# A change to a kernel

A Trainium2 kernel in raw Bass. Each change is traced through the code before it is run; then its result is given, and at the end why.

## The inputs

From the reference program:

~~~python
kernel_name = 'mk_prb_d1_jaxref_r8_a59249'
_drawn_inputs = setup_inputs
def setup_inputs(seed: int=0):
    np.random.seed(seed)
    _w = jnp.asarray
    def _L0_attn_setup():
        import jax, jax.numpy as jnp
        import numpy as np
        B, S, HID = (2, 256, 128)
        H, DH = (16, 64)
        RAMP = 32
        NEG = -1000000000.0
        def _split_heads(x):
            b, s, _ = x.shape
            return x.reshape(b, s, H, DH).transpose(0, 2, 1, 3)
        key = jax.random.key(seed)
        ks = jax.random.split(key, 6)
        sc = 1.0 / np.sqrt(HID)
        return {'query': jax.random.normal(ks[0], (B, S, HID), dtype=jnp.float32), 'Wq': jax.random.normal(ks[1], (HID, H * DH), dtype=jnp.float32) * sc, 'Wk': jax.random.normal(ks[2], (HID, H * DH), dtype=jnp.float32) * sc, 'Wv': jax.random.normal(ks[3], (HID, H * DH), dtype=jnp.float32) * sc, 'Wo': jax.random.normal(ks[4], (H * DH, HID), dtype=jnp.float32) * sc, 'span_val': jax.random.uniform(ks[5], (1, H, 1, 1), dtype=jnp.float32, minval=0.0, maxval=0.2)}
    _L0_attn_in = _L0_attn_setup()
    def _L0_ffn_setup():
        import jax, jax.numpy as jnp
        import numpy as np
        B, S, D_IN, D_OUT = (16, 512, 128, 128)
        ACT_BITS = 8
        QB = float(2 ** (ACT_BITS - 1) - 1)
        key = jax.random.key(seed)
        k1, k2, k3 = jax.random.split(key, 3)
        x = jax.random.normal(k1, (B, S, D_IN), dtype=jnp.float32)
        ternary_weight = jax.random.randint(k2, (D_OUT, D_IN), 0, 3, dtype=jnp.int32)
        bias = jax.random.normal(k3, (D_OUT,), dtype=jnp.float32)
        act_scale = (jnp.max(jnp.abs(x)) / QB).astype(jnp.float32)
        return {'x': x, 'ternary_weight': ternary_weight, 'bias': bias, 'act_scale': act_scale}
    _L0_ffn_in = _L0_ffn_setup()
    _d = {'L0_attn_query': _L0_attn_in['query'], 'L0_attn_Wq': _L0_attn_in['Wq'], 'L0_attn_Wk': _L0_attn_in['Wk'], 'L0_attn_Wv': _L0_attn_in['Wv'], 'L0_attn_Wo': _L0_attn_in['Wo'], 'L0_attn_span_val': _L0_attn_in['span_val'], 'L0_ffn_ternary_weight': _L0_ffn_in['ternary_weight'], 'L0_ffn_bias': _L0_ffn_in['bias'], 'L0_ffn_act_scale': _L0_ffn_in['act_scale']}
    _x0 = _d['L0_attn_query']
    _d['L0_attn_query'] = jax.random.normal(jax.random.fold_in(jax.random.key(seed), 1), (4, 1024, 128), dtype=_x0.dtype)
    del _x0
    return _d
def setup_inputs(seed=0):
    import zlib
    import numpy as np
    out = dict(_drawn_inputs(seed))
    spreads = {}
    factors = {'L0_attn_Wq': 8.0, 'L0_attn_Wk': 8.0, 'L0_attn_span_val': 64.0}
    for name, (base, spread) in spreads.items():
        noise = np.random.default_rng([zlib.crc32(name.encode()), seed]).standard_normal(out[name].shape)
        drawn = base * np.exp(spread * noise) if base else spread * noise
        out[name] = jnp.asarray(drawn.astype(out[name].dtype))
    for name, factor in factors.items():
        out[name] = (out[name] * factor).astype(out[name].dtype)
    return out
~~~

## The kernel

This version passes the check below. Parts that the changes do not touch are left out, as marked.

~~~python
from contextlib import ExitStack
import concourse.bass as bass
from concourse import mybir
ALU = mybir.AluOpType
ACT = mybir.ActivationFunctionType
AX = mybir.AxisListType.X
F32 = mybir.dt.float32
F32R = mybir.dt.float32r
I32 = mybir.dt.int32
U32 = mybir.dt.uint32
P = 128
HALF = 512
RAMP = 32
EPS_LN = 1e-5
EPS_SUM = 1e-8
ACT_QB = 127.0
ROUND = 12582912.0
FLT_MAX = 3.4028234663852886e38
MASKED = -1e30
N_PAIRS = 32
PAIRS_OF_BATCH = 8
PE_PLAN = ("T Q+ K+ S0 S1 S2 M0+ S3 M1+ M2+ M3+ G11- D1- V+ S4 M4+ S5 S6 M5+ S7 M6+ Y1- X W M7+ "
           "D0 G3 M8+ S8 M9+ S9 M10+ M11+ G7 Y0 S10 S11")
ACT_PLAN = "Qhi+ Khi+ E0 E1 E2 E3 ln1- ex1- E4 E5 E6 E7 ln0 ex0 X E8 E9 Z E10 E11"
DVE_PLAN = ("Tc Qlo+ Klo+ R0+ R1+ R2+ R3+ t1- Vs+ u1- R4+ o1- R5+ R6+ Ya1- Z q X W R7+ t0 R8+ u0 "
            "R9+ o0 R10+ R11+ Rc+ Ya0")
POOL_PLAN = "L0 L1 L2 A0 A1 A2 L3 A3 A4 A5 L8 L9 A6 A7 A8 L10 L11 A9 A10 A11 B"
SP_PLAN = "mrow kext+ store-"
TILES = [(0, kb) for kb in range(4)] + [(1, kb) for kb in range(8)]
NT = len(TILES)
MAX_UNITS = ([(j, 0, 128 * (j + 1)) for j in range(4)] + [(j, 0, 512) for j in range(4, 8)]
             + [(j, 512, 128 * (j - 3)) for j in range(4, 8)])
NM = len(MAX_UNITS)
GROUP_OF = {"G3": range(0, 4), "G7": range(4, 8), "G11": range(8, 12)}
def happens(name, i):
    if name == "X":
        return i % PAIRS_OF_BATCH == PAIRS_OF_BATCH - 2 and i < N_PAIRS - PAIRS_OF_BATCH
    if name == "W":
        return i == 1
    if name == "q":
        return i % PAIRS_OF_BATCH < PAIRS_OF_BATCH - 1
    if name == "Z":
        return i < 7
    if name == "B":
        return i in (5, 7, 9)
    if name == "store":
        return i % PAIRS_OF_BATCH == PAIRS_OF_BATCH - 1
    return True
def walk(plan):
    for i in range(-1, N_PAIRS + 1):
        for word in plan.split():
            name = word.rstrip("+-")
            pair = i + (1 if word[-1] == "+" else -1 if word[-1] == "-" else 0)
            if 0 <= pair < N_PAIRS and happens(name, pair):
                yield name, pair
IN_RING = [("X", -2)] + [u for u in walk(PE_PLAN) if u[0][0] in "TQKSMDVYXW"]
PLACE = {u: n for n, u in enumerate(IN_RING)}
NSLOT = 3
def batch_of_turn(i):
    return i // PAIRS_OF_BATCH + 1
def first_col(t):
    c, kb = TILES[t]
    return max(0, kb - 4 * c) * P
def is_diag(t):
    c, kb = TILES[t]
    return kb >= 4 * c
DIAG_UPTO = [sum(is_diag(u) for u in range(t + 1)) for t in range(NT)]
NDIAG = DIAG_UPTO[-1]
def attention_ffn(nc, x_dram, wq_dram, wk_dram, wv_dram, wo_dram, span_dram, tern_dram, bias_dram,
                  scale_dram, out_dram):
    B, S, D = x_dram.shape
    H = span_dram.shape[1]
    DH = wq_dram.shape[1] // H
    NPB = H // 2
    KB = S // P
    HB = HALF // P
    NB = B * KB
    assert D == P and DH == 64 and S == 2 * HALF and B * NPB == N_PAIRS and NPB == PAIRS_OF_BATCH
    ctx = ExitStack()
    with ctx:
        def sb(name, shape, dt=F32):
            return ctx.enter_context(nc.sbuf_tensor(name, shape, dt))
        def sem(name):
            return ctx.enter_context(nc.semaphore(name))
        x_sb = sb("x_sb", [P, NB, D])
        xn_sb = sb("xn_sb", [P, NB * P])
        x1 = sb("x1", [P, S], F32R)
        x2 = sb("x2", [P, S], F32R)
        xf = sb("xf", [P, S])
# ... lines 90 to 102 left out
        v_sb = [sb(f"v_{p}", [P, KB, 2, DH]) for p in range(2)]
        NPROB = 8
        prob = [sb(f"prob_{n}", [P, 2, HALF]) for n in range(NPROB)]
        psumd = [sb(f"psumd_{c}", [P, 2, HALF]) for c in range(2)]
        lnden = sb("lnden", [P, HALF])
        r0 = [sb(f"r0_{c}", [P, HALF]) for c in range(2)]
        rden = sb("rden", [P, HALF])
        o_sb = [sb(f"o_{c}", [P, HALF]) for c in range(2)]
        rowmax = [sb(f"rowmax{p}", [P, P]) for p in range(2)]
        rowmax2 = [sb(f"rowmax2_{p}", [P, 2, HB]) for p in range(2)]
        maxrow = sb("maxrow", [2 * KB, P], F32R)
        causal = sb("causal", [P, HALF])
        ident = sb("ident", [P, P])
        ones = sb("ones", [P, DH])
# ... lines 117 to 123 left out
        tern = sb("tern", [P, P])
        ternT = sb("ternT", [P, P])
# ... lines 126 to 134 left out
        rstd = sb("rstd", [P, NB])
        tmp = sb("tmp", [P, NB])
        ring = ctx.enter_context(nc.psum_tensor("ring", [P, NSLOT, 2, HALF], F32))
        pv = ctx.enter_context(nc.psum_tensor("pv", [P, 2, HALF], F32))
        x_landed = [sem(f"x_landed{b}") for b in range(B)]
        small_landed = sem("small_landed")
        span_landed = sem("span_landed")
# ... lines 142 to 157 left out
        xn_done = sem("xn_done")
        dve_step = sem("dve_step")
        tern_done = sem("tern_done")
        ternT_done = sem("ternT_done")
        fq_step = sem("fq_step")
        turned_ready = sem("turned_ready")
        x1_done = sem("x1_done")
        x2_done = sem("x2_done")
        xf_done = sem("xf_done")
# ... lines 167 to 175 left out
        maxrow_done = sem("maxrow_done")
# ... lines 177 to 184 left out
        lnden_done = sem("lnden_done")
        r0_done = sem("r0_done")
        newton_done = sem("newton_done")
        rden_done = sem("rden_done")
        o_done = sem("o_done")
# ... lines 190 to 192 left out
        ternT_ready = sem("ternT_ready")
        apart = sem("apart")
        block = ctx.enter_context(nc.Block())
        NCONST = 4
        FQ_STEPS = 7
        def slot(name, i):
            return PLACE[name, i] % NSLOT
        def tiles_upto(i, t):
            return i * NT + t + 1
        def halves_upto(i, c):
            return i * 2 + c + 1
        def wait_apart(engine, sem, value):
            engine.wait_ge(sem, value)
            engine.sem_inc(apart, 1)
        @block.sync
        def _(sp):
            def load_input(b):
                sp.dma_start(x_sb[:, b * KB:(b + 1) * KB, :],
                             x_dram[b, :, :].rearrange("(n p) d -> p n d", p=P)).then_inc(x_landed[b], 16)
            load_input(0)
            for n, w in enumerate((wq_dram, wk_dram)):
                sp.dma_start(w_raw[n][:, 0:P], w[:, 0:P]).then_inc(w_first_landed, 16)
            sp.dma_start(wv[:, :], wv_dram[:, :]).then_inc(wv_landed, 16)
            for n, w in enumerate((wq_dram, wk_dram)):
                sp.dma_start(w_raw[n][:, P:H * DH], w[:, P:H * DH]).then_inc(w_rest_landed, 16)
            for b in range(1, B):
                load_input(b)
            sp.dma_start(wo[:, :, :], wo_dram.rearrange("(n p) d -> p n d", p=P)).then_inc(wo_landed, 16)
            def place_key_weights(i, p):
                if i >= 2:
                    sp.wait_ge(exp_done, tiles_upto(i - 2, NT - 1))
                else:
                    sp.wait_ge(lnw_split, 2)
                    sp.wait_ge(ext_done, 4 * (i + 1))
                for h in range(2):
                    head = (i % NPB) * 2 + h
                    sp.dma_start(kext[p][h * DH + 1:h * DH + 3, :].bitcast(F32),
                                 lnw[head:head + 1, :, :].bitcast(F32)).then_inc(kext_landed[p], 16)
            def place_maxrow(i, p):
                if i >= 2:
                    sp.wait_ge(exp_done, tiles_upto(i - 2, NT - 1))
                sp.wait_ge(maxrow_done, i + 1)
                for h in range(2):
                    sp.dma_start(mrow[p][h * DH:h * DH + 1, :].bitcast(F32),
                                 maxrow[h * KB:(h + 1) * KB, :].bitcast(F32)).then_inc(mrow_landed[p], 16)
            def store(b, n0, n1):
                sp.dma_start(out_dram[b, n0 * P:n1 * P, :].rearrange("(n p) d -> p n d", p=P),
                             x_sb[:, b * KB + n0:b * KB + n1, :]).then_inc(out_stored, 16)
            for name, i in walk(SP_PLAN):
                if name == "mrow":
                    place_maxrow(i, i % 2)
                elif name == "kext":
                    place_key_weights(i, i % 2)
                else:
                    b = i // NPB
                    sp.wait_ge(y_added, halves_upto(i, 0))
                    store(b, 0, HB)
                    sp.wait_ge(y_added, halves_upto(i, 1))
                    store(b, HB, KB)
            sp.wait_ge(out_stored, 16 * 2 * B)
# ... lines 253 to 266 left out
            def split_weights(n, cols, landed, value):
                pool.wait_ge(landed, value)
                g.tensor_scalar(w1[n][:, cols], w_raw[n][:, cols], 1.0, None, ALU.mult).then_inc(w_hi_done, 1)
            def rest_of_weights(n, cols, count):
                pool.wait_ge(w_hi_done, count)
                g.tensor_tensor(w2[n][:, cols], w_raw[n][:, cols], w1[n][:, cols].bitcast(F32), ALU.subtract
                                ).then_inc(w_lo_done, 1)
# ... lines 274 to 299 left out
            def add_bias(b):
                pool.wait_ge(small_landed, 48)
                pool.wait_ge(xn_done, KB * (b + 1))
                rows = x_sb[:, b * KB:(b + 1) * KB, :]
                g.tensor_tensor(rows, rows, bias_b[:, :].unsqueeze(1).to_broadcast([P, KB, P]), ALU.add
                                ).then_inc(bias_added, 1)
            add_bias(0)
            def select(i, t):
                lo = first_col(t)
                pool.wait_ge(exp_done, tiles_upto(i, t))
                d = prob[(i * NT + t) % NPROB][:, :, lo:lo + P]
                g.affine_select(out=d, in_=d, compare_op=ALU.is_ge, fill=0.0, base=0,
                                pattern=[[0, 2], [1, P]], channel_multiplier=-1).then_inc(sel_done, 1)
# ... lines 313 to 343 left out
        def _(act):
# ... lines 345 to 348 left out
            for dst, src in ((bias_b[:, :], bias_dram.unsqueeze(0).to_broadcast([P, P])),
                             (scale_b[:, :], scale_dram.to_broadcast([P, 1])),
                             (tern_i[:, :], tern_dram[:, :])):
                act.dma_start(dst, src).then_inc(small_landed, 16)
            a.preload_act_table_set("natural_log_exp_and_others")
            def rstd_start(group, blocks):
                act.wait_ge(var_done, group)
                a.activation(lnv[:, blocks], vpe[:, blocks], ACT.Ln).then_inc(lnv_done, 1)
                act.wait_ge(lnv_done, group)
                a.activation(rs0[:, blocks], lnv[:, blocks], ACT.Exp, scale=-0.5).then_inc(rs0_done, 1)
            def turned(i):
                b = batch_of_turn(i)
                s = slot("X", i)
                if b > 0:
                    act.wait_ge(v_ready, b * NPB)
                    act.wait_ge(fq_step, (b - 1) * FQ_STEPS + 1)
                for c in range(2):
                    cols = slice(c * HALF, (c + 1) * HALF)
                    act.wait_ge(turned_ready, 2 * b + c + 1)
                    a.activation(x1[:, cols], ring[:, s, c, :], ACT.Copy).then_inc(x1_done, 1)
                    a.activation(xf[:, cols], ring[:, s, c, :], ACT.Copy).then_inc(xf_done, 1)
            def high_parts(i, p, name):
                s = slot(name, i)
                act.wait_ge(qk_ready, 2 * i + "QK".index(name) + 1)
                dst = (q1 if name == "Q" else k1)[p]
                a.activation(dst[:, :], ring[:, s, :, :].rearrange("p c n -> p (c n)"), ACT.Copy
                             ).then_inc(hi_done, 1)
            def exps(i, t):
                lo = first_col(t)
                n = i * NT + t
                act.wait_ge(scores_ready, tiles_upto(i, t))
                if n >= NPROB:
                    act.wait_ge(pv_done, n - NPROB + 1)
                    act.wait_ge(acc_done, n - NPROB + 1)
                a.activation(prob[n % NPROB][:, :, lo:HALF], ring[:, slot(f"S{t}", i), :, lo:HALF], ACT.Exp,
                             scale=1.0 / DH).then_inc(exp_done, 1)
            def logarithms(i, c):
                act.wait_ge(den_ready, halves_upto(i, c))
                a.activation(lnden[:, :], ring[:, slot(f"D{c}", i), c, :], ACT.Ln).then_inc(lnden_done, 1)
            def inverses(i, c):
                act.wait_ge(lnden_done, halves_upto(i, c))
                a.activation(r0[c][:, :], lnden[:, :], ACT.Exp, scale=-1.0).then_inc(r0_done, 1)
            rstd_start(1, slice(0, KB))
            turned(-2)
            act.wait_ge(wgt_done, 1)
            a.activation(fq[0:H, :], fq[0:H, :], ACT.Ln).then_inc(lnw_done, 1)
            for name, i in walk(ACT_PLAN):
                if name in ("Qhi", "Khi"):
# ... lines 397 to 400 left out
                    logarithms(i, int(name[2:]))
                elif name[:2] == "ex":
                    inverses(i, int(name[2:]))
                elif name == "X":
                    turned(i)
                elif i == 2:
                    rstd_start(2, slice(KB, NB))
        @block.vector
        def _(dve):
            v = nc.vector
            steps = [0]
            def then(ins):
                steps[0] += 1
                ins.then_inc(dve_step, 1)
                dve.wait_ge(dve_step, steps[0])
            def statistics(b):
                dve.wait_ge(x_landed[b], 16)
                for n in range(b * KB, (b + 1) * KB):
                    last = v.bn_stats(stats[:, n, :], x_sb[:, n, :])
                then(last)
            def variances(n0, n1):
                for n in range(n0, n1):
                    last = v.bn_aggr(mv[:, n, :], stats[:, n, :])
                then(last)
                v.tensor_scalar(vpe[:, n0:n1], mv[:, n0:n1, 1], EPS_LN, None, ALU.add).then_inc(var_done, 1)
            def rstd_finish(group, bl):
                dve.wait_ge(rs0_done, group)
                then(v.tensor_tensor(tmp[:, bl], rs0[:, bl], rs0[:, bl], ALU.mult))
                then(v.tensor_tensor(tmp[:, bl], tmp[:, bl], vpe[:, bl], ALU.mult))
                then(v.tensor_scalar(tmp[:, bl], tmp[:, bl], -0.5, 1.5, ALU.mult, ALU.add))
                then(v.tensor_tensor(rstd[:, bl], rs0[:, bl], tmp[:, bl], ALU.mult))
            def normalise(b):
                for n in range(b * KB, (b + 1) * KB):
                    v.tensor_scalar(xn_sb[:, n * P:(n + 1) * P], x_sb[:, n, :], mv[:, n, 0:1],
                                    rstd[:, n:n + 1], ALU.subtract, ALU.mult).then_inc(xn_done, 1)
            def turned(i):
                b = batch_of_turn(i)
                s = slot("X", i)
                for c in range(2):
                    cols = slice(c * HALF, (c + 1) * HALF)
                    dve.wait_ge(xf_done, 2 * b + c + 1)
                    v.tensor_tensor(x2[:, cols], ring[:, s, c, :], x1[:, cols].bitcast(F32), ALU.subtract
                                    ).then_inc(x2_done, 1)
            def quantisation_scale():
                dve.wait_ge(small_landed, 48)
                then(v.tensor_scalar(sc[:, 0:1], scale_b[:, :], 1e-5, None, ALU.max))
                v.memset(big[:, 0:1], 1e4)
                v.memset(big[:, 1:2], -1e4)
                v.memset(sc[:, 2:3], 0.0)
                v.memset(sc[:, 3:4], 1.0)
                then(v.tensor_scalar(sc[:, 4:5].bitcast(U32), scale_b[:, :], FLT_MAX, None, ALU.is_le))
                v.copy_predicated(sc[:, 2:3], sc[:, 4:5].bitcast(U32), sc[:, 0:1])
                then(v.copy_predicated(sc[:, 3:4], sc[:, 4:5].bitcast(U32), sc[:, 0:1]))
                then(v.reciprocal(sc[:, 5:6], sc[:, 3:4]))
                v.tensor_scalar(tern[:, :], tern_i[:, :], -1.0, None, ALU.add).then_inc(tern_done, 1)
            def quantise(b, step):
                over = xn_sb[:, b * S:(b + 1) * S].bitcast(U32)
                if b or step > 1:
                    dve.wait_ge(fq_step, b * FQ_STEPS + (step - 1))
                else:
                    dve.wait_ge(lnw_split, 2)
                if step == 1:
                    ins = v.tensor_scalar(fq[:, :], xf[:, :], sc[:, 5:6], ACT_QB, ALU.mult, ALU.min)
                elif step == 2:
                    ins = v.tensor_scalar(fq[:, :], fq[:, :], -ACT_QB, ROUND, ALU.max, ALU.add)
                elif step == 3:
                    ins = v.tensor_scalar(fq[:, :], fq[:, :], -ROUND, sc[:, 2:3], ALU.add, ALU.mult)
                elif step == 4:
                    ins = v.tensor_scalar(over, fq[:, :], FLT_MAX, None, ALU.is_gt)
                elif step == 5:
                    ins = v.copy_predicated(fq[:, :], over, big[:, 0:1].to_broadcast([P, S]))
                elif step == 6:
                    ins = v.tensor_scalar(over, fq[:, :], -FLT_MAX, None, ALU.is_lt)
                else:
                    ins = v.copy_predicated(fq[:, :], over, big[:, 1:2].to_broadcast([P, S]))
                ins.then_inc(fq_step, 1)
            def layer_norm_rest(step):
                if step == 0:
                    quantisation_scale()
                if step < 3:
                    statistics(step + 1)
                if step == 2:
                    variances(KB, NB)
                elif step == 3:
                    rstd_finish(2, slice(KB, NB))
                elif step > 3:
                    normalise(step - 3)
            def low_parts(i, p, name):
                s = slot(name, i)
                hi, lo = (q1, q2) if name == "Q" else (k1, k2)
                dve.wait_ge(hi_done, 2 * i + "QK".index(name) + 1)
                v.tensor_tensor(lo[p][:, :], ring[:, s, :, :].rearrange("p c n -> p (c n)"),
                                hi[p][:, :].bitcast(F32), ALU.subtract).then_inc(low_done, 1)
            def weighted_values(i, p):
                s = slot("V", i)
                dve.wait_ge(v_ready, i + 1)
                if i >= 2:
                    dve.wait_ge(pv_done, tiles_upto(i - 2, NT - 1))
                v.tensor_tensor(v_sb[p][:, :, :, :],
                                ring[:, s, :, :].rearrange("p c (k h d) -> p (c k) h d", k=HB, h=2),
                                vtab[:, i % NPB, :, :].unsqueeze(3).to_broadcast([P, KB, 2, DH]),
                                ALU.mult).then_inc(v_done, 1)
# ... lines 503 to 516 left out
            def combine_maxima(i, p):
                dve.wait_ge(max_read, (i + 1) * NM)
                late = rowmax[p][:, 0:2 * KB].rearrange("p (h j) -> p h j", h=2)[:, :, HB:KB]
                v.tensor_tensor(late, late, rowmax2[p][:, :, :], ALU.max).then_inc(rowmax_done, 1)
            def maxima_out(i):
                dve.wait_ge(maxrow_ready, i + 1)
                if i > 0:
                    dve.wait_ge(mrow_landed[1 - i % 2], 32 * ((i + 1) // 2))
                v.tensor_copy(maxrow[:, :], ring[0:2 * KB, slot("T", i), 0, 0:P]).then_inc(maxrow_done, 1)
            def newton_first(i, c):
                den = ring[:, slot(f"D{c}", i), c, :]
                dve.wait_ge(r0_done, halves_upto(i, c))
                v.tensor_tensor(den, den, r0[c][:, :], ALU.mult).then_inc(newton_done, 1)
            def newton_second(i, c):
                den = ring[:, slot(f"D{c}", i), c, :]
                dve.wait_ge(newton_done, halves_upto(i, c))
                v.scalar_tensor_tensor(out=rden[:, :], in0=den, scalar=2.0, in1=r0[c][:, :],
                                       op0=ALU.subtract, op1=ALU.mult).then_inc(rden_done, 1)
            def normalise_values(i, c):
                dve.wait_ge(rden_done, halves_upto(i, c))
                dve.wait_ge(pv_done, tiles_upto(i, HB - 1 if c == 0 else NT - 1))
                v.scalar_tensor_tensor(out=o_sb[c][:, :], in0=pv[:, c, :], scalar=-1.0, in1=rden[:, :],
                                       op0=ALU.mult, op1=ALU.mult).then_inc(o_done, 1)
            def add_output(i, c):
                b = i // NPB
                dve.wait_ge(y_ready, halves_upto(i, c))
                dve.wait_ge(bias_added, b + 1)
                rows = x_sb[:, b * KB + c * HB:b * KB + (c + 1) * HB, :]
                v.tensor_tensor(rows, rows, ring[:, slot(f"Y{c}", i), c, :].rearrange("p (n d) -> p n d", n=HB),
                                ALU.add).then_inc(y_added, 1)
            for p in range(2):
                v.memset(kext[p][:, :].bitcast(F32), 0.0)
                then(v.memset(mrow[p][:, :].bitcast(F32), 0.0))
                for h in range(2):
                    v.memset(kext[p][h * DH:h * DH + 1, :].bitcast(F32), -1.0).then_inc(ext_done, 1)
                    v.memset(mrow[p][h * DH:h * DH + 3, :].bitcast(F32), 1.0).then_inc(ext_done, 1)
                v.memset(rowmax[p][:, :], 0.0)
            statistics(0)
            variances(0, KB)
            rstd_finish(1, slice(0, KB))
            normalise(0)
            dve.wait_ge(consts_done, NCONST)
            dve.wait_ge(span_landed, 32)
            then(v.tensor_scalar(span_b[:, :], span_b[:, :], float(S), None, ALU.mult))
            for h in range(H):
                last = v.tensor_scalar(mask[:, h // 2, :, h % 2], key_no[:, :], span_b[:, h:h + 1],
                                       1.0 / (RAMP + 1), ALU.add, ALU.mult)
            then(last)
            then(v.tensor_scalar(mask[:, :, :, :], mask[:, :, :, :], 0.0, 1.0, ALU.max, ALU.min))
            turned(-2)
            then(v.tensor_scalar(wrec[:, :, :, :], mask[:, :, :, :], EPS_SUM, None, ALU.add))
            then(v.reciprocal(wrec[:, :, :, :], wrec[:, :, :, :]))
            then(v.tensor_tensor(vtab[:, :, :, :], mask[:, :, :, :], wrec[:, :, :, :], ALU.mult))
            for name, i in walk(DVE_PLAN):
# ... lines 571 to 587 left out
                    add_output(i, int(name[2:]))
                elif name == "q":
                    quantise(i // NPB, i % NPB + 1)
                elif name == "X":
                    turned(i)
                elif name == "Z":
                    layer_norm_rest(i)
                else:
                    dve.wait_ge(ternT_ready, 1)
                    v.tensor_copy(ternT[:, :], ring[:, slot("W", i), 0, 0:P]).then_inc(ternT_done, 1)
        @block.tensor
        def _(pe):
            t_ = nc.tensor
            def slot_left(name, i):
                n = PLACE[name, i]
                if n < NSLOT:
                    return
                unit, j = IN_RING[n - NSLOT]
                if unit[0] == "S":
                    pe.wait_ge(exp_done, tiles_upto(j, int(unit[1:])))
                elif unit[0] == "M":
                    pe.wait_ge(max_read, j * NM + int(unit[1:]) + 1)
                elif unit in "QK":
                    pe.wait_ge(low_done, 2 * j + "QK".index(unit) + 1)
                elif unit == "V":
                    pe.wait_ge(v_done, j + 1)
                elif unit == "T":
                    pe.wait_ge(maxrow_done, j + 1)
                elif unit[0] == "D":
                    pe.wait_ge(rden_done, halves_upto(j, int(unit[1:])))
                elif unit[0] == "Y":
                    pe.wait_ge(y_added, halves_upto(j, int(unit[1:])))
                elif unit == "X":
                    pe.wait_ge(x2_done, 2 * batch_of_turn(j) + 2)
                else:
                    pe.wait_ge(ternT_done, 1)
            def turn(i):
                b = batch_of_turn(i)
                s = slot("X", i)
                for c in range(2):
                    pe.wait_ge(xn_done, b * KB + (c + 1) * HB)
                    for k in range(HB):
                        n = b * KB + c * HB + k
                        last = t_.transpose(ring[:, s, c, k * P:(k + 1) * P], xn_sb[:, n * P:(n + 1) * P],
                                            ident[:, :])
                    last.then_inc(turned_ready, 1)
            def projection(i, name):
                s = slot(name, i)
                n = "QK".index(name)
                cols = slice((i % NPB) * P, (i % NPB + 1) * P)
                if name == "Q":
                    pe.wait_ge(w_lo_done, 2 if i == 0 else 4)
                for c in range(2):
                    if name == "Q":
                        pe.wait_ge(x2_done, 2 * (i // NPB) + c + 1)
                    rows = slice(c * HALF, (c + 1) * HALF)
                    t_.matmul(ring[:, s, c, :], w1[n][:, cols], x1[:, rows], start=True, stop=False)
                    t_.matmul(ring[:, s, c, :], w1[n][:, cols], x2[:, rows], start=False, stop=False)
                    last = t_.matmul(ring[:, s, c, :], w2[n][:, cols], x1[:, rows], start=False, stop=True)
                last.then_inc(qk_ready, 1)
            def values(i):
                s = slot("V", i)
                pe.wait_ge(wv_landed, 16)
                for kb in range(KB):
                    last = t_.matmul(ring[:, s, kb // HB, (kb % HB) * P:(kb % HB + 1) * P],
                                     xf[:, kb * P:(kb + 1) * P], wv[:, (i % NPB) * P:(i % NPB + 1) * P],
                                     start=True, stop=True)
                last.then_inc(v_ready, 1)
            def max_unit(i, p, m):
                j, k0, n = MAX_UNITS[m]
                s = slot(f"M{m}", i)
                if m == 0:
                    pe.wait_ge(hi_done, 2 * i + 2)
                for h in range(2):
                    rows = slice(h * DH, (h + 1) * DH)
                    last = t_.matmul(ring[:, s, h, 0:n], q1[p][rows, j * P:(j + 1) * P],
                                     k1[p][rows, k0:k0 + n], start=True, stop=True)
                last.then_inc(max_ready, 1)
            def turn_maxima(i, p):
                pe.wait_ge(rowmax_done, i + 1)
                t_.transpose(ring[:, slot("T", i), 0, 0:P], rowmax[p][:, :], ident[:, :]
                             ).then_inc(maxrow_ready, 1)
            def scores_of(i, p, t):
                c, kb = TILES[t]
                s = slot(f"S{t}", i)
                lo = first_col(t)
                cols = slice(c * HALF + lo, (c + 1) * HALF)
                keys = slice(kb * P, (kb + 1) * P)
                if t == 0:
                    pe.wait_ge(low_done, 2 * i + 2)
                    if i < 2:
                        pe.wait_ge(ext_done, 4 * (i + 1))
                    pe.wait_ge(kext_landed[p], 32 * (i // 2 + 1))
                    pe.wait_ge(mrow_landed[p], 32 * (i // 2 + 1))
                parts = ((k1, q1), (k1, q2), (k2, q1), (kext, mrow))
                for at, (k, q) in enumerate(parts):
                    for h in range(2):
                        rows = slice(h * DH, (h + 1) * DH)
                        last = t_.matmul(ring[:, s, h, lo:HALF], k[p][rows, keys], q[p][rows, cols],
                                         start=(at == 0), stop=(at == len(parts) - 1))
                last.then_inc(scores_ready, 1)
            def value_products(i, p, t):
                c, kb = TILES[t]
                lo = first_col(t)
                if is_diag(t):
                    pe.wait_ge(sel_done, i * NDIAG + DIAG_UPTO[t])
                else:
                    pe.wait_ge(exp_done, tiles_upto(i, t))
                if kb == 0 and i > 0:
                    pe.wait_ge(o_done, halves_upto(i - 1, c))
                if t == 0:
                    pe.wait_ge(v_done, i + 1)
                for h in range(2):
                    last = t_.matmul(pv[h * DH:(h + 1) * DH, c, lo:HALF], v_sb[p][:, kb, h, :],
                                     prob[(i * NT + t) % NPROB][:, h, lo:HALF], start=(kb == 0),
                                     stop=(kb == HB * (c + 1) - 1))
                last.then_inc(pv_done, 1)
            def denominators(i, c):
                s = slot(f"D{c}", i)
                pe.wait_ge(acc_done, tiles_upto(i, HB - 1 if c == 0 else NT - 1))
                for h in range(2):
                    last = t_.matmul(ring[h * DH:(h + 1) * DH, s, c, :], ones[:, :], psumd[c][:, h, :],
                                     start=True, stop=True)
                last.then_inc(den_ready, 1)
            def output_projection(i, c):
                s = slot(f"Y{c}", i)
                with_ffn = i % NPB == NPB - 1
                pe.wait_ge(o_done, halves_upto(i, c))
                if i == 0 and c == 0:
                    pe.wait_ge(wo_landed, 16)
                if with_ffn:
                    pe.wait_ge(ternT_done, 1)
                    pe.wait_ge(fq_step, (i // NPB + 1) * FQ_STEPS)
                for k in range(HB):
                    out = ring[:, s, c, k * P:(k + 1) * P]
                    last = t_.matmul(out, o_sb[c][:, k * P:(k + 1) * P], wo[:, i % NPB, :], start=True,
                                     stop=not with_ffn)
                    if with_ffn:
                        last = t_.matmul(out, fq[:, c * HALF + k * P:c * HALF + (k + 1) * P], ternT[:, :],
                                         start=False, stop=True)
                last.then_inc(y_ready, 1)
            pe.wait_ge(consts_done, NCONST)
            turn(-2)
            for name, i in walk(PE_PLAN):
                if (name, i) in PLACE:
                    slot_left(name, i)
                if name in GROUP_OF:
                    for t in GROUP_OF[name]:
                        value_products(i, i % 2, t)
                elif name == "T":
# ... lines 738 to 747 left out
                    denominators(i, int(name[1:]))
                elif name[0] == "Y":
                    output_projection(i, int(name[1:]))
                elif name == "X":
                    turn(i)
                else:
                    pe.wait_ge(tern_done, 1)
                    t_.transpose(ring[:, slot("W", i), 0, 0:P], tern[:, :], ident[:, :]).then_inc(ternT_ready, 1)
_INS = ["L0_attn_query", "L0_attn_Wq", "L0_attn_Wk", "L0_attn_Wv", "L0_attn_Wo", "L0_attn_span_val",
        "L0_ffn_ternary_weight", "L0_ffn_bias", "L0_ffn_act_scale"]
def kernel(**inputs):
    import concourse.bacc as bacc
    import numpy as np
    from concourse.bass_utils import run_bass_kernel_spmd
    nc = bacc.Bacc("TRN2", target_bir_lowering=False, num_devices=1)
    arrays, args = {}, []
    for name in _INS:
        a = np.ascontiguousarray(inputs[name])
        if a.ndim == 0:
            a = a.reshape(1, 1)
        arrays[f"in_{name}"] = a
        args.append(nc.dram_tensor(f"in_{name}", a.shape, mybir.dt.from_np(a.dtype), kind="ExternalInput").ap())
    shape = inputs["L0_attn_query"].shape
    args.append(nc.dram_tensor("out_0", shape, F32, kind="ExternalOutput").ap())
    attention_ffn(nc, *args)
    r = run_bass_kernel_spmd(nc, [arrays], core_ids=[0])
    return r.results[0]["out_0"]
~~~

## The check

Each version is built for the chip and then run in the instruction-level simulator with its race detector on. The run must end, and the outputs must be finite and agree with the reference within bounds. A version can fail by a data race, a semaphore race, a deadlock, NaN or inf, wrong values, a read of memory that it has not written, or a refusal by the build. The simulator fills memory that was never written with NaN and refuses most reads of bytes that still belong to an earlier tile.

## Change 1, to the kernel above

~~~diff
--- before.py
+++ after.py
@@ -19,12 +19,12 @@
 MASKED = -1e30
 N_PAIRS = 32
 PAIRS_OF_BATCH = 8
-PE_PLAN = ("T Q+ K+ S0 S1 S2 M0+ S3 M1+ M2+ M3+ G11- D1- V+ S4 M4+ S5 S6 M5+ S7 M6+ Y1- X W M7+ "
-           "D0 G3 M8+ S8 M9+ S9 M10+ M11+ G7 Y0 S10 S11")
-ACT_PLAN = "Qhi+ Khi+ E0 E1 E2 E3 ln1- ex1- E4 E5 E6 E7 ln0 ex0 X E8 E9 Z E10 E11"
-DVE_PLAN = ("Tc Qlo+ Klo+ R0+ R1+ R2+ R3+ t1- Vs+ u1- R4+ o1- R5+ R6+ Ya1- Z q X W R7+ t0 R8+ u0 "
-            "R9+ o0 R10+ R11+ Rc+ Ya0")
-POOL_PLAN = "L0 L1 L2 A0 A1 A2 L3 A3 A4 A5 L8 L9 A6 A7 A8 L10 L11 A9 A10 A11 B"
+PE_PLAN = ("T Q+ K+ G11- M0+ M1+ S0 S1 S2 M2+ D1- M3+ V+ S3 S4 M4+ S5 S6 M5+ Y1- X0 M6+ M7+ S7 D0 G3 "
+           "M8+ S8 S9 S10 M9+ Y0 M10+ M11+ X1 W S11 G7")
+ACT_PLAN = "Z Qhi+ Khi+ E0 E1 E2 ln1- ex1- E3 E4 E5 E6 X0 E7 ln0 ex0 E8 E9 E10 X1 E11"
+DVE_PLAN = ("Tc Z Qlo+ Klo+ R0+ R1+ R2+ R3+ t1- Vs+ u1- R4+ o1- R5+ Ya1- X0 R6+ R7+ t0 u0 R8+ o0 q R9+ "
+            "R10+ Ya0 X1 W R11+ Rc+")
+POOL_PLAN = "L0 A0 L1 A1 L2 A2 L3 A3 A4 A5 A6 A7 L8 L9 L10 L11 A8 A9 A10 A11 B"
 SP_PLAN = "mrow kext+ store-"
 TILES = [(0, kb) for kb in range(4)] + [(1, kb) for kb in range(8)]
 NT = len(TILES)
@@ -32,15 +32,16 @@
              + [(j, 512, 128 * (j - 3)) for j in range(4, 8)])
 NM = len(MAX_UNITS)
 GROUP_OF = {"G3": range(0, 4), "G7": range(4, 8), "G11": range(8, 12)}
+STEP_OF = {0: 0, 1: 1, 2: 2, 3: 3, 5: 4, 8: 5, 9: 6}
 def happens(name, i):
-    if name == "X":
+    if name in ("X0", "X1"):
         return i % PAIRS_OF_BATCH == PAIRS_OF_BATCH - 2 and i < N_PAIRS - PAIRS_OF_BATCH
     if name == "W":
         return i == 1
     if name == "q":
         return i % PAIRS_OF_BATCH < PAIRS_OF_BATCH - 1
     if name == "Z":
-        return i < 7
+        return i in STEP_OF
     if name == "B":
         return i in (5, 7, 9)
     if name == "store":
@@ -53,8 +54,10 @@
             pair = i + (1 if word[-1] == "+" else -1 if word[-1] == "-" else 0)
             if 0 <= pair < N_PAIRS and happens(name, pair):
                 yield name, pair
-IN_RING = [("X", -2)] + [u for u in walk(PE_PLAN) if u[0][0] in "TQKSMDVYXW"]
+IN_RING = [("X", -2)] + [u for u in walk(PE_PLAN) if u[0][0] in "QKSMV"]
+IN_BESIDE = [u for u in walk(PE_PLAN) if u[0][0] in "TDYXW"]
 PLACE = {u: n for n, u in enumerate(IN_RING)}
+PLACE_BESIDE = {u: n for n, u in enumerate(IN_BESIDE)}
 NSLOT = 3
 def batch_of_turn(i):
     return i // PAIRS_OF_BATCH + 1
@@ -135,7 +138,8 @@
         rstd = sb("rstd", [P, NB])
         tmp = sb("tmp", [P, NB])
         ring = ctx.enter_context(nc.psum_tensor("ring", [P, NSLOT, 2, HALF], F32))
-        pv = ctx.enter_context(nc.psum_tensor("pv", [P, 2, HALF], F32))
+        beside = ctx.enter_context(nc.psum_tensor("beside", [P, HALF], F32))
+        pv = ctx.enter_context(nc.psum_tensor("pv", [P, HALF], F32))
         x_landed = [sem(f"x_landed{b}") for b in range(B)]
         small_landed = sem("small_landed")
         span_landed = sem("span_landed")
@@ -356,17 +360,14 @@
                 a.activation(lnv[:, blocks], vpe[:, blocks], ACT.Ln).then_inc(lnv_done, 1)
                 act.wait_ge(lnv_done, group)
                 a.activation(rs0[:, blocks], lnv[:, blocks], ACT.Exp, scale=-0.5).then_inc(rs0_done, 1)
-            def turned(i):
-                b = batch_of_turn(i)
-                s = slot("X", i)
-                if b > 0:
+            def turned(b, c, src):
+                cols = slice(c * HALF, (c + 1) * HALF)
+                if b > 0 and c == 0:
                     act.wait_ge(v_ready, b * NPB)
                     act.wait_ge(fq_step, (b - 1) * FQ_STEPS + 1)
-                for c in range(2):
-                    cols = slice(c * HALF, (c + 1) * HALF)
-                    act.wait_ge(turned_ready, 2 * b + c + 1)
-                    a.activation(x1[:, cols], ring[:, s, c, :], ACT.Copy).then_inc(x1_done, 1)
-                    a.activation(xf[:, cols], ring[:, s, c, :], ACT.Copy).then_inc(xf_done, 1)
+                act.wait_ge(turned_ready, 2 * b + c + 1)
+                a.activation(x1[:, cols], src, ACT.Copy).then_inc(x1_done, 1)
+                a.activation(xf[:, cols], src, ACT.Copy).then_inc(xf_done, 1)
             def high_parts(i, p, name):
                 s = slot(name, i)
                 act.wait_ge(qk_ready, 2 * i + "QK".index(name) + 1)
@@ -384,12 +385,13 @@
                              scale=1.0 / DH).then_inc(exp_done, 1)
             def logarithms(i, c):
                 act.wait_ge(den_ready, halves_upto(i, c))
-                a.activation(lnden[:, :], ring[:, slot(f"D{c}", i), c, :], ACT.Ln).then_inc(lnden_done, 1)
+                a.activation(lnden[:, :], beside[:, :], ACT.Ln).then_inc(lnden_done, 1)
             def inverses(i, c):
                 act.wait_ge(lnden_done, halves_upto(i, c))
                 a.activation(r0[c][:, :], lnden[:, :], ACT.Exp, scale=-1.0).then_inc(r0_done, 1)
             rstd_start(1, slice(0, KB))
-            turned(-2)
+            for c in range(2):
+                turned(0, c, ring[:, slot("X", -2), c, :])
             act.wait_ge(wgt_done, 1)
             a.activation(fq[0:H, :], fq[0:H, :], ACT.Ln).then_inc(lnw_done, 1)
             for name, i in walk(ACT_PLAN):
@@ -401,9 +403,9 @@
                     logarithms(i, int(name[2:]))
                 elif name[:2] == "ex":
                     inverses(i, int(name[2:]))
-                elif name == "X":
-                    turned(i)
-                elif i == 2:
+                elif name[0] == "X":
+                    turned(batch_of_turn(i), int(name[1:]), beside[:, :])
+                elif i == 5:
                     rstd_start(2, slice(KB, NB))
         @block.vector
         def _(dve):
@@ -433,14 +435,10 @@
                 for n in range(b * KB, (b + 1) * KB):
                     v.tensor_scalar(xn_sb[:, n * P:(n + 1) * P], x_sb[:, n, :], mv[:, n, 0:1],
                                     rstd[:, n:n + 1], ALU.subtract, ALU.mult).then_inc(xn_done, 1)
-            def turned(i):
-                b = batch_of_turn(i)
-                s = slot("X", i)
-                for c in range(2):
-                    cols = slice(c * HALF, (c + 1) * HALF)
-                    dve.wait_ge(xf_done, 2 * b + c + 1)
-                    v.tensor_tensor(x2[:, cols], ring[:, s, c, :], x1[:, cols].bitcast(F32), ALU.subtract
-                                    ).then_inc(x2_done, 1)
+            def turned(b, c, src):
+                cols = slice(c * HALF, (c + 1) * HALF)
+                dve.wait_ge(xf_done, 2 * b + c + 1)
+                v.tensor_tensor(x2[:, cols], src, x1[:, cols].bitcast(F32), ALU.subtract).then_inc(x2_done, 1)
             def quantisation_scale():
                 dve.wait_ge(small_landed, 48)
                 then(v.tensor_scalar(sc[:, 0:1], scale_b[:, :], 1e-5, None, ALU.max))
@@ -479,11 +477,11 @@
                     quantisation_scale()
                 if step < 3:
                     statistics(step + 1)
-                if step == 2:
+                if step == 3:
                     variances(KB, NB)
-                elif step == 3:
+                elif step == 4:
                     rstd_finish(2, slice(KB, NB))
-                elif step > 3:
+                if step > 3:
                     normalise(step - 3)
             def low_parts(i, p, name):
                 s = slot(name, i)
@@ -522,27 +520,25 @@
                 dve.wait_ge(maxrow_ready, i + 1)
                 if i > 0:
                     dve.wait_ge(mrow_landed[1 - i % 2], 32 * ((i + 1) // 2))
-                v.tensor_copy(maxrow[:, :], ring[0:2 * KB, slot("T", i), 0, 0:P]).then_inc(maxrow_done, 1)
+                v.tensor_copy(maxrow[:, :], beside[0:2 * KB, 0:P]).then_inc(maxrow_done, 1)
             def newton_first(i, c):
-                den = ring[:, slot(f"D{c}", i), c, :]
                 dve.wait_ge(r0_done, halves_upto(i, c))
-                v.tensor_tensor(den, den, r0[c][:, :], ALU.mult).then_inc(newton_done, 1)
+                v.tensor_tensor(beside[:, :], beside[:, :], r0[c][:, :], ALU.mult).then_inc(newton_done, 1)
             def newton_second(i, c):
-                den = ring[:, slot(f"D{c}", i), c, :]
                 dve.wait_ge(newton_done, halves_upto(i, c))
-                v.scalar_tensor_tensor(out=rden[:, :], in0=den, scalar=2.0, in1=r0[c][:, :],
+                v.scalar_tensor_tensor(out=rden[:, :], in0=beside[:, :], scalar=2.0, in1=r0[c][:, :],
                                        op0=ALU.subtract, op1=ALU.mult).then_inc(rden_done, 1)
             def normalise_values(i, c):
                 dve.wait_ge(rden_done, halves_upto(i, c))
                 dve.wait_ge(pv_done, tiles_upto(i, HB - 1 if c == 0 else NT - 1))
-                v.scalar_tensor_tensor(out=o_sb[c][:, :], in0=pv[:, c, :], scalar=-1.0, in1=rden[:, :],
+                v.scalar_tensor_tensor(out=o_sb[c][:, :], in0=pv[:, :], scalar=-1.0, in1=rden[:, :],
                                        op0=ALU.mult, op1=ALU.mult).then_inc(o_done, 1)
             def add_output(i, c):
                 b = i // NPB
                 dve.wait_ge(y_ready, halves_upto(i, c))
                 dve.wait_ge(bias_added, b + 1)
                 rows = x_sb[:, b * KB + c * HB:b * KB + (c + 1) * HB, :]
-                v.tensor_tensor(rows, rows, ring[:, slot(f"Y{c}", i), c, :].rearrange("p (n d) -> p n d", n=HB),
+                v.tensor_tensor(rows, rows, beside[:, :].rearrange("p (n d) -> p n d", n=HB),
                                 ALU.add).then_inc(y_added, 1)
             for p in range(2):
                 v.memset(kext[p][:, :].bitcast(F32), 0.0)
@@ -563,7 +559,8 @@
                                        1.0 / (RAMP + 1), ALU.add, ALU.mult)
             then(last)
             then(v.tensor_scalar(mask[:, :, :, :], mask[:, :, :, :], 0.0, 1.0, ALU.max, ALU.min))
-            turned(-2)
+            for c in range(2):
+                turned(0, c, ring[:, slot("X", -2), c, :])
             then(v.tensor_scalar(wrec[:, :, :, :], mask[:, :, :, :], EPS_SUM, None, ALU.add))
             then(v.reciprocal(wrec[:, :, :, :], wrec[:, :, :, :]))
             then(v.tensor_tensor(vtab[:, :, :, :], mask[:, :, :, :], wrec[:, :, :, :], ALU.mult))
@@ -588,13 +585,13 @@
                     add_output(i, int(name[2:]))
                 elif name == "q":
                     quantise(i // NPB, i % NPB + 1)
-                elif name == "X":
-                    turned(i)
+                elif name[0] == "X":
+                    turned(batch_of_turn(i), int(name[1:]), beside[:, :])
                 elif name == "Z":
-                    layer_norm_rest(i)
+                    layer_norm_rest(STEP_OF[i])
                 else:
                     dve.wait_ge(ternT_ready, 1)
-                    v.tensor_copy(ternT[:, :], ring[:, slot("W", i), 0, 0:P]).then_inc(ternT_done, 1)
+                    v.tensor_copy(ternT[:, :], beside[:, 0:P]).then_inc(ternT_done, 1)
         @block.tensor
         def _(pe):
             t_ = nc.tensor
@@ -611,26 +608,29 @@
                     pe.wait_ge(low_done, 2 * j + "QK".index(unit) + 1)
                 elif unit == "V":
                     pe.wait_ge(v_done, j + 1)
-                elif unit == "T":
+                else:
+                    pe.wait_ge(x2_done, 2)
+            def beside_left(name, i):
+                n = PLACE_BESIDE[name, i]
+                if n == 0:
+                    return
+                unit, j = IN_BESIDE[n - 1]
+                if unit == "T":
                     pe.wait_ge(maxrow_done, j + 1)
                 elif unit[0] == "D":
                     pe.wait_ge(rden_done, halves_upto(j, int(unit[1:])))
                 elif unit[0] == "Y":
                     pe.wait_ge(y_added, halves_upto(j, int(unit[1:])))
-                elif unit == "X":
-                    pe.wait_ge(x2_done, 2 * batch_of_turn(j) + 2)
+                elif unit[0] == "X":
+                    pe.wait_ge(x2_done, 2 * batch_of_turn(j) + int(unit[1:]) + 1)
                 else:
                     pe.wait_ge(ternT_done, 1)
-            def turn(i):
-                b = batch_of_turn(i)
-                s = slot("X", i)
-                for c in range(2):
-                    pe.wait_ge(xn_done, b * KB + (c + 1) * HB)
-                    for k in range(HB):
-                        n = b * KB + c * HB + k
-                        last = t_.transpose(ring[:, s, c, k * P:(k + 1) * P], xn_sb[:, n * P:(n + 1) * P],
-                                            ident[:, :])
-                    last.then_inc(turned_ready, 1)
+            def turn(b, c, out):
+                pe.wait_ge(xn_done, b * KB + (c + 1) * HB)
+                for k in range(HB):
+                    n = b * KB + c * HB + k
+                    last = t_.transpose(out[:, k * P:(k + 1) * P], xn_sb[:, n * P:(n + 1) * P], ident[:, :])
+                last.then_inc(turned_ready, 1)
             def projection(i, name):
                 s = slot(name, i)
                 n = "QK".index(name)
@@ -665,7 +665,7 @@
                 last.then_inc(max_ready, 1)
             def turn_maxima(i, p):
                 pe.wait_ge(rowmax_done, i + 1)
-                t_.transpose(ring[:, slot("T", i), 0, 0:P], rowmax[p][:, :], ident[:, :]
+                t_.transpose(beside[:, 0:P], rowmax[p][:, :], ident[:, :]
                              ).then_inc(maxrow_ready, 1)
             def scores_of(i, p, t):
                 c, kb = TILES[t]
@@ -693,24 +693,22 @@
                     pe.wait_ge(sel_done, i * NDIAG + DIAG_UPTO[t])
                 else:
                     pe.wait_ge(exp_done, tiles_upto(i, t))
-                if kb == 0 and i > 0:
-                    pe.wait_ge(o_done, halves_upto(i - 1, c))
+                if kb == 0 and (c == 1 or i > 0):
+                    pe.wait_ge(o_done, halves_upto(i, 0) if c == 1 else halves_upto(i - 1, 1))
                 if t == 0:
                     pe.wait_ge(v_done, i + 1)
                 for h in range(2):
-                    last = t_.matmul(pv[h * DH:(h + 1) * DH, c, lo:HALF], v_sb[p][:, kb, h, :],
+                    last = t_.matmul(pv[h * DH:(h + 1) * DH, lo:HALF], v_sb[p][:, kb, h, :],
                                      prob[(i * NT + t) % NPROB][:, h, lo:HALF], start=(kb == 0),
                                      stop=(kb == HB * (c + 1) - 1))
                 last.then_inc(pv_done, 1)
             def denominators(i, c):
-                s = slot(f"D{c}", i)
                 pe.wait_ge(acc_done, tiles_upto(i, HB - 1 if c == 0 else NT - 1))
                 for h in range(2):
-                    last = t_.matmul(ring[h * DH:(h + 1) * DH, s, c, :], ones[:, :], psumd[c][:, h, :],
+                    last = t_.matmul(beside[h * DH:(h + 1) * DH, :], ones[:, :], psumd[c][:, h, :],
                                      start=True, stop=True)
                 last.then_inc(den_ready, 1)
             def output_projection(i, c):
-                s = slot(f"Y{c}", i)
                 with_ffn = i % NPB == NPB - 1
                 pe.wait_ge(o_done, halves_upto(i, c))
                 if i == 0 and c == 0:
@@ -719,7 +717,7 @@
                     pe.wait_ge(ternT_done, 1)
                     pe.wait_ge(fq_step, (i // NPB + 1) * FQ_STEPS)
                 for k in range(HB):
-                    out = ring[:, s, c, k * P:(k + 1) * P]
+                    out = beside[:, k * P:(k + 1) * P]
                     last = t_.matmul(out, o_sb[c][:, k * P:(k + 1) * P], wo[:, i % NPB, :], start=True,
                                      stop=not with_ffn)
                     if with_ffn:
@@ -727,10 +725,13 @@
                                          start=False, stop=True)
                 last.then_inc(y_ready, 1)
             pe.wait_ge(consts_done, NCONST)
-            turn(-2)
+            for c in range(2):
+                turn(0, c, ring[:, slot("X", -2), c, :])
             for name, i in walk(PE_PLAN):
                 if (name, i) in PLACE:
                     slot_left(name, i)
+                elif (name, i) in PLACE_BESIDE:
+                    beside_left(name, i)
                 if name in GROUP_OF:
                     for t in GROUP_OF[name]:
                         value_products(i, i % 2, t)
@@ -748,11 +749,11 @@
                     denominators(i, int(name[1:]))
                 elif name[0] == "Y":
                     output_projection(i, int(name[1:]))
-                elif name == "X":
-                    turn(i)
+                elif name[0] == "X":
+                    turn(batch_of_turn(i), int(name[1:]), beside[:, :])
                 else:
                     pe.wait_ge(tern_done, 1)
-                    t_.transpose(ring[:, slot("W", i), 0, 0:P], tern[:, :], ident[:, :]).then_inc(ternT_ready, 1)
+                    t_.transpose(beside[:, 0:P], tern[:, :], ident[:, :]).then_inc(ternT_ready, 1)
 _INS = ["L0_attn_query", "L0_attn_Wq", "L0_attn_Wk", "L0_attn_Wv", "L0_attn_Wo", "L0_attn_span_val",
         "L0_ffn_ternary_weight", "L0_ffn_bias", "L0_ffn_act_scale"]
 def kernel(**inputs):
~~~

### Trace

1. Hunks in order.
 - All plans except SP are reordered. X splits into X0 and X1, one per half.
 - `STEP_OF` maps pairs 0,1,2,3,5,8,9 to layer-norm steps 0-6.
 - `IN_RING` keeps Q, K, S, M, V; `IN_BESIDE` holds T, D, Y, X, W.
 - PSUM: `ring` takes 6 banks, `beside` 1, `pv` shrinks from 2 to 1.
 - ACT and DVE `turned` take (b, c, src). `logarithms`, the Newton steps, `maxima_out`, `add_output` and the W copy read `beside`; `normalise_values` reads the single `pv`.
 - PE gains `beside_left`; `value_products` gets new o_done waits; D, Y, T, X, W write `beside`.

2. PSUM space: `[P, NSLOT, 2, HALF]` fp32 is 12 KiB, plus 2 + 2 KiB, making 16 KiB and 8 banks. Every `beside` output is at most 512 fp32 columns in one bank. Operands on PSUM remain PE, ACT and DVE only; `newton_first` has one PSUM input and one SBUF input.

3. Can `pv` be overwritten before it is read? PE order is G3(i), G7(i), G11(i) in trip i+1, G3(i+1). G3(i) waits o_done >= 2i, so for i=1 that is 2, given by o1(0). G7(i) waits `halves_upto(i, 0)` = 2i+1, given by o0(i). For i=0 G3 has no wait and needs none. DVE o0 waits pv_done 12i+4 and o1 waits 12i+12. G7 and G11 form one accumulation, started at kb=0 over all 512 columns, with no other `pv` write between them. The two waits close both directions.

4. `beside` order in a trip is T, D1-, Y1-, X0, D0, Y0, X1, W. Each entry waits for its predecessor's last reader:
 - D1(i-1) waits maxrow_done i+1.
 - Y1(i-1) waits rden_done 2i; D0(i) waits y_added 2i.
 - In trip 6, D0 waits x2_done 2*1+0+1 = 3.
 - Y0(i) waits rden_done 2i+1.
 - X1(6) waits y_added 13, and T(7) waits x2_done 4.
 - In trip 1, W waits y_added 3 and T(2) waits ternT_done 1.

 Within a D, ACT's Ln waits den_ready, the DVE write waits r0_done, and the second step waits newton_done. In X, DVE waits xf_done, after both ACT copies. No two engines meet on the bank.

5. Y puts four column groups in one bank. On a with-ffn pair the second matmul of group k directly follows its starter, so no other start clears its bits first. The Trainium skill's PSUM page says a start clears the bank's bits, not its data, so earlier groups survive.

6. Ring start: X n=0, Q(0) 1, K(0) 2, M0(0) 3. M0(0) takes slot 0 after `pe.wait_ge(x2_done, 2)`. M1 waits low_done 1, M2 waits low_done 2. The trip ends with M11(0) at n=15; Q(1) at 16 waits for M9.

7. Deadlock, middle trip i. The ring has 27 units. Reuse waits, in PE order:
 - Q:R10, K:R11, M0:E11 of i-1, M1:Qlo, S0:Klo, S1:R0, S2:R1, M2:E0, M3:E1, V:E2.
 - S3:R2, S4:R3, M4:Vs, S5:E3, S6:E4, M5:R4, M6:E5, M7:E6, S7:R5.
 - M8:R6, S8:R7, S9:E7, S10:R8, M9:E8, M10:E9, M11:E10, S11:R9.

 Does DVE reach them? t1- stands before Vs and needs D1-; D1- is before M3 and needs A11(i-1) and Tc. R4 needs M4, after Vs. R5 needs M5, which needs R4 and E4. Ya1- needs Y1-, after M5 and o1-. t0 needs ex0, hence E7, hence S7, which needs only R5. o0 needs G3. R9 needs M9, before Y0. Ya0 follows R10, whose M10 needs E9 and comes after Y0. R11 needs M11, before X1. No cycle.

8. ACT and the 8 prob buffers: E0(i) needs tile 4 of i-1 (G7, issued); E4-E7 need tiles 8-11 (G11-, issued before S0). E8 needs pv_done 12i+1, from G3, issued before S8. E11 needs tile 3. G7(i) needs E4-E7 and o0 only. Pool's A3 needs L3, placed before it; L8 needs E8, which needs A1. The Pool sequence advances.

9. X timing: ACT X0(6) waits v_ready 8; V(7) is in trip 6 before X0. It also waits fq_step 1, from q(0). X0(14) needs fq_step 8, from q(8). Half 1 follows half 0 on ACT, so the c==0 guard covers it; the Q and K reads of x1 and x2 precede V on PE. Q(8) in trip 7 waits x2_done 3 and 4.

10. Layer norm: Z(3) runs variances and gives var_done 2. ACT Z(5), first in its trip, waits for it; DVE Z(5) waits rs0_done 2 and then normalises batch 1. Statistics ran at 0, 1, 2. Batch 2 is normalised at 8 (xn_done 24), batch 3 at 9. X(6), X(14), X(22) come later.

11. Does B jam Pool? The batch mapping is left out; the widest printed need per B in order is xn_done 16, 24, 32. B(7) could wait for Z(8). Z(8) needs Tc(8), T(8), Rc(8) and Ya0(7); none needs Pool after A11(7), which stands before B. The delay ends at Z(8).

12. fq: q(8) overwrites fq after Y1(7). DVE's Ya1-(7), which waits y_ready, stands before q in trip 8. Y0(7) waits fq_step 7, from q(6). `sc` and `tern` come from Z(0), before q(0) and W(1).

13. Other reuses: r0[0] is rewritten by ex0(i) only after D0(i), which follows Ya1(i-1), later on DVE than u0(i-1). v_sb is rewritten after pv_done of i-1, with G11- before V+. q2 and k2 are rewritten after Q and K, behind S11(i-1) on PE.

14. End: in trip 31 S0 reuses M10(31)'s slot; S3 waits E0, S7 E4, S11 E8. E8 needs G3, issued before S8. Trip 32 runs G11, D1, Y1 and DVE t1, u1, o1, Ya1 in matching order. SP's store waits y_added 64.

15. The bodies of add and maxima are partly left out; the printed lines show each select still preceding its addition. The Trainium skill's GPSIMD page warns that Pool order alone is no barrier between different cores' partitions.

16. Weighing: no fault was found. The riskiest access is G7's start into the single `pv` bank while o0 reads it, closed by `pe.wait_ge(o_done, halves_upto(i, 0) if c == 1 ...)`. The remaining doubt is the unseen bodies and a missed cycle. The forecast is a pass.

Verdict before the run: it passes the check (chance of passing: 88 in 100).

### Result

The version passed the check. It also gave the right result on a Trainium2 chip.

## Why change 1 passed

A near version failed with a data race:

~~~text
PsumBankConflict: PSUM bank conflict (core 0): DVE READ(ring) and the earlier Activation READ(ring) both use PSUM bank 0, partitions 0-31, and nothing orders them: the earlier instruction is Activation instruction #9 and engine DVE is only synchronized with Activation instructions through #8.
Prior Instruction I-1907 : ACT Activation out=[dt.float32@xf_set:[[1024, 128], [1, 512]]] in=[dt.float32@ring_set:[[3072, 128], [1, 512]], 0, 1, 0] func=ActivationFunctionType.Copy  update:S[xf_done]++1
[cut]
~~~

From that version to this one:

~~~diff
--- before.py
+++ after.py
@@ -21,5 +21,5 @@
 PAIRS_OF_BATCH = 8
 PE_PLAN = ("T Q+ K+ G11- M0+ M1+ S0 S1 S2 M2+ D1- M3+ V+ S3 S4 M4+ S5 S6 M5+ Y1- X0 M6+ M7+ S7 D0 G3 "
-           "M8+ S8 S9 S10 M9+ Y0 X1 W M10+ M11+ S11 G7")
+           "M8+ S8 S9 S10 M9+ Y0 M10+ M11+ X1 W S11 G7")
 ACT_PLAN = "Z Qhi+ Khi+ E0 E1 E2 ln1- ex1- E3 E4 E5 E6 X0 E7 ln0 ex0 E8 E9 E10 X1 E11"
 DVE_PLAN = ("Tc Z Qlo+ Klo+ R0+ R1+ R2+ R3+ t1- Vs+ u1- R4+ o1- R5+ Ya1- X0 R6+ R7+ t0 u0 R8+ o0 q R9+ "
@@ -438,5 +438,5 @@
             def turned(b, c, src):
                 cols = slice(c * HALF, (c + 1) * HALF)
-                dve.wait_ge(x1_done, 2 * b + c + 1)
+                dve.wait_ge(xf_done, 2 * b + c + 1)
                 v.tensor_tensor(x2[:, cols], src, x1[:, cols].bitcast(F32), ALU.subtract).then_inc(x2_done, 1)
             def quantisation_scale():
@@ -611,5 +611,4 @@
                 else:
                     pe.wait_ge(x2_done, 2)
-                    pe.wait_ge(xf_done, 2)
             def beside_left(name, i):
                 n = PLACE_BESIDE[name, i]
@@ -625,5 +624,4 @@
                 elif unit[0] == "X":
                     pe.wait_ge(x2_done, 2 * batch_of_turn(j) + int(unit[1:]) + 1)
-                    pe.wait_ge(xf_done, 2 * batch_of_turn(j) + int(unit[1:]) + 1)
                 else:
                     pe.wait_ge(ternT_done, 1)
~~~

In the first turn the ACT engine reads each PSUM half twice, incrementing `x1_done` and then `xf_done`, and DVE reads the same half for `x2`. The SBUF operand `x1` needs only the first copy; the bank needs both to have ended. `dve.wait_ge(xf_done, 2 * b + c + 1)` keeps the engines apart.

The near version had `dve.wait_ge(x1_done, 2 * b + c + 1)`. Its message fits: the earlier access is the Copy that updates `xf_done`, Activation instruction #9, while DVE is ordered only through #8, likely the `x1` copy. Bank 0 is half 0 of `slot("X", -2)` = 0. The DVE instruction is not printed in full; it is likely the first `x2` subtraction. Both are reads, so no data dependence orders them. The message and the Trainium skill's PSUM page agree on the rule: two engines on one bank and quadrant conflict, reads included. The page says real hardware raises an error there and can return wrong data.

The near version's PE waits on `xf_done` protected only later PE writes. Here x2_done follows xf_done, so they can go: `pe.wait_ge(x2_done, 2)` and the one in `beside_left` cover both readers.

The moved `X1 W` in `PE_PLAN` is a separate mend, which the message does not report. In the near version W in trip 1 stands before M10+ and waits for Ya0, which follows R10+ on DVE, and R10+ needs M10+. By the printed plans that is a cycle; `M10+ M11+ X1 W` breaks it.

The trace in hindsight. The forecast was right. Step 4 decided it: "DVE waits xf_done, after both ACT copies"; step 16 ranked the G7 start higher, though the near run broke at the step 4 wait. Step 7 is false in "S7, which needs only R5": R5 is S7's slot wait, but PE order also puts M6 and M7 (E5, E6) and Y1- (o1-) ahead of it. Those come earlier in the other queues, so no cycle follows. The recounted ring waits, 27 units and semaphore values hold. Steps 11 and 15 rested on left-out bodies, and step 8 did for A3 needing L3. The pass settles the doubt over a missed cycle and the unseen bodies for this run.

To carry over. When a change moves or rewrites a PSUM turn that one engine copies twice and another reads, check that the other engine waits for the last copy from the bank, even if its data needs only the first and all accesses are reads.
